# A change to a kernel

A Trainium2 kernel in raw Bass. Each change is traced through the code before it is run; then its result is given, and at the end why.

## The inputs

From the reference program:

~~~python
kernel_name = 'mk_macaron_d2_jaxref_r4_a7f0a1'
~~~

The reference program's inputs, by name, type and shape:

~~~text
L0_attn_x: float32 [4, 1024, 256]
L0_attn_Wq: float32 [256, 256]
L0_attn_bq: float32 [256]
L0_attn_Wk: float32 [256, 256]
L0_attn_bk: float32 [256]
L0_attn_Wv: float32 [256, 256]
L0_attn_bv: float32 [256]
L0_attn_Wo: float32 [256, 256]
L0_attn_bo: float32 [256]
L0_ffn_w_gate: int32 [768, 256]
L0_ffn_w_up: int32 [768, 256]
L0_ffn_w_down: int32 [256, 768]
L1_attn_Wq: float32 [256, 256]
L1_attn_Wk: float32 [256, 256]
L1_attn_Wv: float32 [256, 256]
L1_attn_Wo: float32 [256, 256]
L1_attn_bo: float32 [256]
L1_ffn_w1: float32 [256, 1024]
L1_ffn_b1: float32 [1024]
L1_ffn_w2: float32 [1024, 256]
L1_ffn_b2: float32 [256]
~~~

## The kernel

This version passes the check below. Parts that the changes do not touch are left out, as marked.

~~~python
from contextlib import ExitStack
import concourse.bass as bass
from concourse import mybir
F32 = mybir.dt.float32
F32R = mybir.dt.float32r
BF16 = mybir.dt.bfloat16
F16 = mybir.dt.float16
I32 = mybir.dt.int32
ALU = mybir.AluOpType
ACT = mybir.ActivationFunctionType
AX = mybir.AxisListType
P = 128
B, S, D = 4, 1024, 256
H, HD = 16, 16
TILES = B * S // P
CT = 4
CHUNK = CT * P
CHUNKS = TILES // CT
KD = D // P
# ... lines 20 to 26 left out
GH = 4
# ... lines 28 to 92 left out
def alloc_front(nc, E, ctx, name):
    def sb(n, shape, dt):
        return ctx.enter_context(nc.sbuf_tensor(f"{name}_{n}", shape, dt))
    E.mean, E.rstd = sb("ln_mean", [P, TILES], F32), sb("ln_rstd", [P, TILES], F32)
    E.ln_a, E.ln_b, E.ln_c = (sb(f"ln_{n}", [P, TILES], F32) for n in "abc")
    E.std = sb("ln_std", [P, TILES], F32)
    E.xn = sb("xn", [P, 2, CT, D], F32)
    E.xt = [sb(f"xt_{n}", [P, 2, KD, CHUNK], F32R) for n in ("hi", "lo")]
    E.counts = sb("counts", [1, 4], F32)
# ... lines 102 to 104 left out
def norm_variance(v, E, step, var, at, n=0):
    me, ve, mo, vo = (E.stats[:, at, i] for i in (1, 2, 4, 5))
    a, b, c = E.ln_a[:, at], E.ln_b[:, at], E.ln_c[:, at]
    before = n
    def chain(ins):
        nonlocal n
        n += 1
        ins.then_inc(step, 1)
# ... lines 113 to 117 left out
    v.scalar_tensor_tensor(out=b, in0=c, scalar=0.25, in1=a, op0=ALU.mult, op1=ALU.add).then_inc(var, 1)
# ... lines 119 to 123 left out
def norm_rstd(v, E, step, std, at, n):
    a, b, c = E.ln_a[:, at], E.ln_b[:, at], E.ln_c[:, at]
    def chain(ins):
        nonlocal n
        n += 1
        ins.then_inc(step, 1)
# ... lines 130 to 136 left out
def norm_root(act, E, var, std, at):
    act.wait_ge(var, 1)
    act.activation(E.std[:, at], E.ln_b[:, at], ACT.Sqrt).then_inc(std, 1)
# ... lines 140 to 142 left out
def normalise(v, E, c, par, s, rows=None):
    for t in range(CT):
        at = bass.ds((c if rows is None else rows) * CT + t, 1)
        ins = v.tensor_scalar(E.xn[:, par, t:t + 1, :], E.x[:, at, :], E.mean[:, at], E.rstd[:, at],
                              ALU.subtract, ALU.mult)
    ins.then_inc(s["xn_ready"], 1)
def turn(pe, E, T, c, par, s, first=False, ready=None):
    pe.wait_ge(s["xn_ready"], c + 1 if ready is None else ready)
    if not first:
        pe.wait_ge(s["hi_ready"], c * KD)
        pe.wait_ge(s["lo_ready"], c * KD)
    for k in range(KD):
        for t in range(CT):
            mm = pe.transpose(T[:, k, t * P:(t + 1) * P], E.xn[:, par, t, k * P:(k + 1) * P], E.ident[:, :])
        mm.then_inc(s["turned"], 1)
def part_hi(act, E, T, c, par, s):
    for k in range(KD):
        act.wait_ge(s["turned"], c * KD + k + 1)
        act.activation(E.xt[0][:, par, k, :], T[:, k, :], ACT.Copy).then_inc(s["hi_ready"], 1)
def part_lo(v, E, T, c, par, s):
    for k in range(KD):
        v.wait_ge(s["hi_ready"], c * KD + k + 1)
        v.tensor_tensor(E.xt[1][:, par, k, :], T[:, k, :], E.xt[0][:, par, k, :].bitcast(F32),
                        ALU.subtract).then_inc(s["lo_ready"], 1)
def new_semaphore(nc, E, name):
    sem = nc.alloc_semaphore(name)
    E.semaphores.append(sem)
    return sem
def semaphores(nc, E, name, *names):
    return {n: new_semaphore(nc, E, f"{name}_{n}") for n in names}
def clear_semaphores(nc, E):
    nc.clear_and_free_semaphores(E.semaphores)
    nc.all_engine_barrier()
    E.semaphores = []
def statistics(v, E, c):
    for t in range(CT):
        ins = v.bn_stats(E.stats[:, bass.ds(c * CT + t, 1), :], E.x[:, bass.ds(c * CT + t, 1), :])
    return ins
class Split:
    def __init__(self, nc, E, ctx, name, jobs, tables=()):
        self.jobs, self.name, self.tables = jobs, name, tables
        self.tables_in = new_semaphore(nc, E, f"{name}_tables_in")
        self.landed = [new_semaphore(nc, E, f"{name}_in{i}") for i in range(len(jobs))]
        self.raw, self.value = [], []
        for i, (_, _, k, n, whole) in enumerate(jobs):
            self.raw.append(ctx.enter_context(nc.sbuf_tensor(f"{name}_raw{i}", [P, k, n], I32 if whole else F32)))
            self.value.append(ctx.enter_context(nc.sbuf_tensor(f"{name}_value{i}", [P, k, n], F32)) if whole else self.raw[i])
    def load(self, sp, i):
        _, src, k, n, _ = self.jobs[i]
        sp.dma_start(self.raw[i][:, :, :], src.rearrange("(k p) n -> p k n", p=P)).then_inc(self.landed[i], 16)
    def hi(self, eng, i):
        return eng.tensor_copy(self.jobs[i][0][0][:, :, :], self.value[i][:, :, :])
    def lo(self, eng, i, at=slice(None)):
        hi, lo = self.jobs[i][0]
        return eng.tensor_tensor(lo[:, at, :], self.value[i][:, at, :], hi[:, at, :].bitcast(F32), ALU.subtract)
def load_stage(nc, E, name, jobs, late, small, x_dram=None, ident=None):
    with ExitStack() as ctx:
        s = semaphores(nc, E, name, "x", "small", "cast", "hi", "hi_scalar", "peaks", "peak", "peak_all", "next_step", "next_var",
                       "next_std", "ident", "xn_ready", "turned", "hi_ready", "lo_ready")
        split = Split(nc, E, ctx, name, jobs)
        peaks = ctx.enter_context(nc.sbuf_tensor(f"{name}_peaks", [P, len(jobs)], F32))
        peak = ctx.enter_context(nc.sbuf_tensor(f"{name}_peak", [P, 1], F32))
        peak_all = ctx.enter_context(nc.sbuf_tensor(f"{name}_peak_all", [P, 1], F32))
# ... lines 206 to 212 stand in the diff
                sp.dma_start(E.ident[:, :], ident).then_inc(s["ident"], 16)
            for i in range(len(jobs)):
                split.load(sp, i)
            for tile, src in small:
                sp.dma_start(tile, src).then_inc(s["small"], 16)
            for c, landed in enumerate(x_in):
                sp.dma_start(E.x[:, c * CT:(c + 1) * CT, :],
                             x_dram[c * CHUNK:(c + 1) * CHUNK, :].rearrange("(t p) f -> p t f", p=P)).then_inc(landed, 16)
            for i in range(len(late.jobs)):
                late.load(sp, i)
            for tile, src in late.tables:
                sp.dma_start(tile, src).then_inc(late.tables_in, 16)
            sp.wait_ge(s["small"], 16 * len(small))
        @block.tensor
        def _(pe):
            if ident is not None:
                pe.wait_ge(s["ident"], 16)
            turn(pe, E, T, 0, 0, s, True)
        @block.scalar
        def _(act):
            def front():
                norm_root(act, E, s["next_var"], s["next_std"], NEXT)
                part_hi(act, E, T, 0, 0, s)
            if not integer:
                front()
            for i in range(len(jobs)):
                act.wait_ge(split.landed[i], 16)
                if integer:
                    act.activation(split.value[i][:, :, :], split.raw[i][:, :, :], ACT.Copy).then_inc(s["cast"], 1)
                elif i == 1:
                    act.activation(jobs[i][0][0][:, :, :], split.value[i][:, :, :], ACT.Copy).then_inc(s["hi_scalar"], 1)
            if integer:
                front()
        @block.vector
        def _(v):
# ... lines 248 to 251 left out
            if not integer:
                front()
                part_lo(v, E, T, 0, 0, s)
                v.wait_ge(split.landed[0], 16)
# ... lines 256 to 268 left out
            for c, landed in enumerate(x_in):
                v.wait_ge(landed, 16)
                last = statistics(v, E, c)
                if c == 0:
                    last.then_inc(s["next_step"], 1)
                    v.wait_ge(s["next_step"], 1)
# ... lines 275 to 282 left out
        def _(p):
            for i in range(0 if integer else 1, len(jobs)):
                if integer:
                    p.wait_ge(s["hi"], i + 1)
                else:
                    p.wait_ge(s["hi_scalar"], 1)
                split.lo(p, i, slice(None) if integer else slice(0, jobs[i][2] // 2))
            if integer:
                p.wait_ge(s["peak"], 1)
                p.partition_all_reduce(peak_all[:, :], peak[:, :], P, bass.bass_isa.ReduceOp.max).then_inc(s["peak_all"], 1)
def ffn_stage(nc, E, name, gated, out_dram=None, late=None, follow=False):
    F = (HID0 if gated else HID1) // P
    with ExitStack() as ctx:
        def sb(n, shape, dt):
            return ctx.enter_context(nc.sbuf_tensor(f"{name}_{n}", shape, dt))
        h = sb("h", [P, 2, CHUNK], F32)
        h_parts = [sb(f"h_{n}", [P, 2, CHUNK], F32R) for n in ("hi", "lo")]
        gate_act = sb("gate_act", [P, 2, CHUNK], F32) if gated else None
        xb = None if gated else sb("xb", [P, 2, CT, D], F32)
        up_ps = ctx.enter_context(nc.psum_tensor(f"{name}_up", [P, 2, 2 if gated else 1, CHUNK], F32))
        acc = ctx.enter_context(nc.psum_tensor(f"{name}_acc", [P, CT, D], F32))
        T = ctx.enter_context(nc.psum_tensor(f"{name}_T", [P, KD, CHUNK], F32))
# ... lines 305 to 311 stand in the diff
            def path(whole):
                def up(c, par, f, first):
                    if f == 0:
                        pe.wait_ge(s["hi_ready"], c * KD + KD)
                        pe.wait_ge(s["lo_ready"], c * KD + KD)
                    if not first or f >= 2:
                        pe.wait_ge(used, c * F + f - 1)
                    cols = slice(f * P, (f + 1) * P)
                    for g, w in enumerate(E.w_up):
                        for k in range(KD):
                            mm = three_pass(pe, up_ps[:, f % 2, g, :], pair(w, slice(None), k, cols),
                                            pair(E.xt, slice(None), par, k, slice(None)), k == 0, k == KD - 1,
                                            whole=0 if whole else None)
                        mm.then_inc(s["up_ready"] if g == len(E.w_up) - 1 else s["gate_done"], 1)
                def down(c, f, first):
                    pe.wait_ge(s["h_hi"], c * F + f + 1)
                    pe.wait_ge(s["h_lo"], c * F + f + 1)
                    for t in range(CT):
                        if f == 0 and t % 2 == 0 and not first:
                            pe.wait_ge(s["x_new"], c * 2 - 1 + t // 2)
                        mm = three_pass(pe, acc[:, t, :], pair(h_parts, slice(None), f % 2, slice(t * P, (t + 1) * P)),
# ... lines 333 to 355 left out
        def _(act):
            norm_root(act, E, s["ln_var"], s["ln_std"], ALL)
            def body(c, par, use, first, last):
                for f in range(F):
                    act.wait_ge(s["gate_done"] if gated else s["up_ready"], c * F + f + 1)
                    if gated:
                        if not first or f >= 2:
                            act.wait_ge(s["h_ready"], c * F + f - 1)
                        act.activation(gate_act[:, f % 2, :], up_ps[:, f % 2, 0, :], ACT.Silu,
                                       scale=DEQ).then_inc(s["gate_ready"], 1)
                    else:
                        if not first or f >= 2:
                            act.wait_ge(s["h_lo"], c * F + f - 1)
                        act.activation(h[:, f % 2, :], up_ps[:, f % 2, 0, :], ACT.Gelu,
                                       bias=E.b1[:, f:f + 1]).then_inc(s["h_ready"], 1)
                    act.wait_ge(s["h_ready"], c * F + f + 1)
                    if not first or f >= 2:
                        act.wait_ge(s["down_done"], c * F + f - 1)
                    act.activation(h_parts[0][:, f % 2, :], h[:, f % 2, :], ACT.Copy).then_inc(s["h_hi"], 1)
                    if f == 1 and follow and last:
                        norm_root(act, E, s["next_var"], s["next_std"], NEXT)
                    if f == 3 and (follow or not last):
                        part_hi(act, E, T, c + 1, 1 - par, s)
            each_chunk(act, body)
        @block.gpsimd
        def _(p):
            def add_bias(c, par):
                for t in range(CT):
                    ins = p.tensor_tensor(xb[:, par, t:t + 1, :], E.x[:, bass.ds(c * CT + t, 1), :],
                                          E.b2_half[:, :].unsqueeze(1), ALU.add)
                ins.then_inc(s["xb_ready"], 1)
            if not gated:
                add_bias(0, 0)
            def body(c, par, use, first, last):
                if not (gated or last):
                    if not first:
                        p.wait_ge(s["x_new"], c * 2)
                    add_bias(c + 1, 1 - par)
            if late is not None:
                for i in range(len(late.jobs)):
                    p.wait_ge(late.landed[i], 16)
                    late.hi(p, i).then_inc(s["late_hi"], 1)
                    p.wait_ge(s["late_hi"], i + 1)
                    late.lo(p, i).then_inc(s["late_lo"], 1)
                    p.wait_ge(s["late_lo"], i + 1)
            if not gated:
                each_chunk(p, body)
        @block.vector
        def _(v):
# ... lines 405 to 407 left out
            def finish(c, par, halves=(0, 1)):
                for q in halves:
# ... lines 410 to 413 left out
                    at = bass.ds(c * CT + 2 * q, 2)
                    v.scalar_tensor_tensor(out=E.x[:, at, :], in0=acc[:, 2 * q:2 * q + 2, :],
                                           scalar=0.5 * DEQ if gated else 0.5,
                                           in1=E.x[:, at, :] if gated else xb[:, par, 2 * q:2 * q + 2, :],
                                           op0=ALU.mult, op1=ALU.add).then_inc(s["x_new"], 1)
            def measure(c):
                if out_dram is None:
                    v.wait_ge(s["x_new"], c * 2 + 2)
                    statistics(v, E, c)
            def body(c, par, use, first, last):
                if not last:
                    if not first:
                        v.wait_ge(s["turned"], c * KD)
                    normalise(v, E, c + 1, 1 - par, s)
                for f in range(F):
                    if gated:
# ... lines 430 to 433 left out
                        v.scalar_tensor_tensor(out=h[:, f % 2, :], in0=up_ps[:, f % 2, 1, :], scalar=DEQ,
                                               in1=gate_act[:, f % 2, :], op0=ALU.mult, op1=ALU.mult).then_inc(s["h_ready"], 1)
# ... lines 436 to 448 left out
                    if f == 1 and follow and last:
                        norm_rstd(v, E, s["next_step"], s["next_std"], NEXT, n)
                        v.wait_ge(s["turned"], c * KD)
# ... lines 452 to 457 left out
        if late is not None and late.tables:
            @block.sync
            def _(sp):
                sp.wait_ge(late.tables_in, 16 * len(late.tables))
        if out_dram is not None:
            @block.sync
            def _(sp):
                def body(c, par, use, first, last):
                    sp.wait_ge(s["x_new"], c * 2 + 2)
                    sp.dma_start(out_dram[bass.ds(c * CHUNK, CHUNK), :].rearrange("(t p) f -> p t f", p=P),
                                 E.x[:, bass.ds(c * CT, CT), :]).then_inc(s["stored"], 16)
                each_chunk(sp, body)
                sp.wait_ge(s["stored"], 16 * CHUNKS)
def qkv_stage(nc, E, name, rope):
    QK = 2 * KD
    with ExitStack() as ctx:
        def sb(n, shape, dt):
            return ctx.enter_context(nc.sbuf_tensor(f"{name}_{n}", shape, dt))
        qf = sb("qf", [P, QK, CHUNK], F32) if rope else None
        raw = sb("raw", [P, QK, CHUNK], F32) if rope else None
        swapped = sb("swapped", [P, CHUNK], F32) if rope else None
        cos_part = sb("cos_part", [P, 2, CHUNK], F32) if rope else None
        parts = sb("parts", [P, 2, QK, PARTS, CHUNK], F32R)
# ... lines 481 to 486 left out
            peak_product = sb("peak_product", [1, 1], F32)
        T = ctx.enter_context(nc.psum_tensor(f"{name}_T", [P, KD, CHUNK], F32))
        qk_ps = ctx.enter_context(nc.psum_tensor(f"{name}_qk", [P, QK, CHUNK], F32))
        v_ps = ctx.enter_context(nc.psum_tensor(f"{name}_v", [P, CT, D], F32))
        s = semaphores(nc, E, name, "ln_step", "ln_var", "ln_std", "xn_ready", "turned", "hi_ready", "lo_ready",
                       "qk_ready", "raw_ready", "swap_ready", "cos_ready", "sin_ready", "rope_ready", "p1_ready",
                       "p2_ready", "v_ready", "vt_ready", "peaks_ready", "top_ready",
                       "peak_ready", "peak_all", "peak_product")
# ... lines 495 to 501 stand in the diff
        def _(pe):
            def body(c, par, use, last):
                first = opening(c)
                pe.wait_ge(s["hi_ready"], c * KD + KD)
                pe.wait_ge(s["lo_ready"], c * KD + KD)
                for i in range(QK):
                    w, half = (E.wq, E.wk)[i // KD], i % KD
                    if not first:
                        pe.wait_ge(taken, c * QK + i + 1 - QK)
                    for k in range(KD):
                        mm = three_pass(pe, qk_ps[:, i, :], pair(w, slice(None), k, slice(half * P, (half + 1) * P)),
                                        pair(E.xt, slice(None), par, k, slice(None)), k == 0, k == KD - 1)
                    mm.then_inc(s["qk_ready"], 1)
                if not last:
                    turn(pe, E, T, c + 1, 1 - par, s)
                for t in range(CT):
                    if t % 2 == 0 and not first:
                        pe.wait_ge(s["vt_ready"], c * 2 - 1 + t // 2)
                    for k in range(KD):
                        mm = three_pass(pe, v_ps[:, t, :], pair(E.xt, slice(None), par, k, slice(t * P, (t + 1) * P)),
                                        pair(E.wv, slice(None), k, slice(None)), k == 0, k == KD - 1)
                    if t % 2:
                        mm.then_inc(s["v_ready"], 1)
            each_chunk_lagged(pe, body)
# ... lines 526 to 545 left out
        def store_v(eng, c, par, use):
            if not (isinstance(use, int) and use == 0):
                eng.wait_ge(v_out[par], use * 16)
            for q in range(2):
                eng.wait_ge(s["v_ready"], c * 2 + q + 1)
                dst, src = vt[:, par, 2 * q:2 * q + 2, :], v_ps[:, 2 * q:2 * q + 2, :]
                if rope:
                    ins = eng.activation(dst, src, ACT.Copy)
                else:
                    ins = eng.tensor_tensor(dst, src, E.bv[:, :].unsqueeze(1).to_broadcast([P, 2, D]), ALU.add)
                ins.then_inc(s["vt_ready"], 1)
        @block.scalar
        def _(act):
            norm_root(act, E, s["ln_var"], s["ln_std"], ALL)
            def parts_free(c, par, use, i):
                if i == 0 and not (isinstance(use, int) and use == 0):
                    act.wait_ge(parts_out[par], use * (16 * QK))
            def read(c, par, use, i):
                n = c * QK + i
                act.wait_ge(s["qk_ready"], n + 1)
                if rope:
                    if not opening(c):
                        act.wait_ge(s["rope_ready"], n + 1 - QK)
                    act.activation(raw[:, i, :], qk_ps[:, i, :], ACT.Copy,
                                   scale=1.0 / HD if i < KD else 1.0).then_inc(s["raw_ready"], 1)
                else:
                    parts_free(c, par, use, i)
                    act.activation(parts[:, par, i, 0, :], qk_ps[:, i, :], ACT.Identity,
                                   bias=E.b_qk[:, i:i + 1]).then_inc(s["p1_ready"], 1)
            def first_part(c, par, use, i):
                parts_free(c, par, use, i)
                act.wait_ge(s["rope_ready"], c * QK + i + 1)
                act.activation(parts[:, par, i, 0, :], qf[:, i, :], ACT.Copy).then_inc(s["p1_ready"], 1)
            def step(tile, one):
                if tile:
                    read(*tile)
                    c, par, _, i = tile
                    if i == QK - 1 and not (isinstance(c, int) and c == CHUNKS - 1):
                        part_hi(act, E, T, c + 1, 1 - par, s)
                if one and rope:
                    first_part(*one)
            def finish(c, par, use):
                if rope:
                    store_v(act, c, par, use)
            each_tile(act, step, finish=finish)
        @block.gpsimd
        def _(p):
            def times_cos(c, par, use, i):
                n = c * QK + i
                p.wait_ge(s["raw_ready"], n + 1)
                if not (opening(c) and i < 2):
                    p.wait_ge(s["rope_ready"], n - 1)
                p.tensor_tensor(cos_part[:, i % 2, :], raw[:, i, :], E.cos[:, par, :], ALU.mult).then_inc(s["cos_ready"], 1)
            def rest_part(c, par, use, i):
                p.wait_ge(s["p1_ready"], c * QK + i + 1)
                p.tensor_tensor(parts[:, par, i, 1, :], qf[:, i, :], parts[:, par, i, 0, :].bitcast(F32),
                                ALU.subtract).then_inc(s["p2_ready"], 1)
            def step(tile, one):
                if tile:
                    times_cos(*tile)
                if one:
                    rest_part(*one)
            if rope:
                each_tile(p, step)
                p.wait_ge(s["peak_ready"], 1)
                p.partition_all_reduce(peak_all[:, :], peak[:, :], P, bass.bass_isa.ReduceOp.max).then_inc(s["peak_all"], 1)
        @block.vector
        def _(v):
# ... lines 614 to 616 left out
            def rotate(tile, one):
# ... lines 618 to 625 left out
                if tile:
                    v.stream_shuffle(swapped[:, :], raw[:, i, :], [j ^ 1 for j in range(32)]).then_inc(s["swap_ready"], 1)
                    v.wait_ge(s["swap_ready"], n + 1)
                    v.tensor_tensor(swapped[:, :], swapped[:, :], E.sin[:, par, :], ALU.mult).then_inc(s["sin_ready"], 1)
# ... lines 630 to 633 left out
                    v.tensor_tensor(qf[:, i, :], swapped[:, :], cos_part[:, i % 2, :], ALU.add).then_inc(s["rope_ready"], 1)
# ... lines 635 to 644 left out
            def start(c, par, use, last):
                if not last:
                    if not opening(c):
                        v.wait_ge(s["turned"], c * KD)
# ... lines 649 to 663 left out
            if rope:
# ... lines 665 to 668 left out
                v.tensor_tensor(peak_product[:, :], peak_all[0:1, 0:1], peak_all[0:1, 1:2], ALU.mult).then_inc(s["peak_product"], 1)
# ... lines 670 to 672 left out
        def _(sp):
            def body(c, par, use, last):
                for i in range(QK):
                    sp.wait_ge(s["p2_ready"], c * QK + i + 1)
                    half = i % KD
                    dst = (E.q_dram, E.k_dram)[i // KD][:, half * P:(half + 1) * P, bass.ds(c * CHUNK, CHUNK)]
                    sp.dma_start(dst.rearrange("g p n -> p g n"), parts[:, par, i, :, :].bitcast(F32)).then_inc(parts_out[par], 16)
                sp.wait_ge(s["vt_ready"], c * 2 + 2)
                sp.dma_start(E.v_dram[bass.ds(c * CHUNK, CHUNK), :].rearrange("(t p) f -> p t f", p=P),
                             vt[:, par, :, :]).then_inc(v_out[par], 16)
            each_chunk_lagged(sp, body)
            for par in range(2):
                sp.wait_ge(parts_out[par], 16 * QK * CHUNKS // 2)
                sp.wait_ge(v_out[par], 16 * CHUNKS // 2)
# ... lines 687 to 690 left out
class Plan:
    def __init__(self, masked, below, slack):
# ... lines 693 to 722 left out
        at = [(at_u[a], ("unit", a)) for a in range(self.NU)]
# ... lines 724 to 762 left out
def alloc_outputs(nc, E, ctx, name, kinds):
    def sb(n, shape):
        return ctx.enter_context(nc.sbuf_tensor(f"{name}_{n}", shape, F32))
    E.kinds = kinds
    E.o_t = sb("o_t", [P, KD, B * S])
    E.sums = sb("sums", [P, kinds, P])
    if kinds == 2:
        E.total, E.total_inv, E.share, E.share_inv, E.w_all, E.w_add = (sb(n, [P, P]) for n in
                                                                        ("total", "total_inv", "share", "share_inv", "w_all", "w_add"))
    E.weights = sb("weights", [P, kinds, P])
# ... lines 773 to 779 stand in the diff
    p.wait_ge(n["stored1"], 16 * GROUPS * (b + 1))
    rows = E.o_dram[b].rearrange("g (j r) s -> (g j) r s", r=VW)
    for kind in range(E.kinds):
        p.dma_start(E.sums[:, kind, :], rows[:, HD + kind, :].rearrange("h (c t) -> h c t", t=P)).then_inc(n["sums_in"], 16)
    for k in range(KD):
        p.dma_start(E.o_t[:, k, b * S:(b + 1) * S], rows[k * H // KD:(k + 1) * H // KD, 0:HD, :]).then_inc(n["o_in"], 16)
def total_sums(p, E, b):
    n = E.o_sem
    p.wait_ge(n["sums_in"], 2 * 16 * (b + 1))
    p.tensor_tensor(E.total[:, :], E.sums[:, 0, :], E.sums[:, 1, :], ALU.add).then_inc(n["total"], 1)
def invert_totals(v, E, b):
    n = E.o_sem
    if E.kinds == 1:
        v.wait_ge(n["sums_in"], 16 * (b + 1))
        if b:
            v.wait_ge(n["weights_out"], 16 * b)
        v.reciprocal(E.weights[:, 0, :], E.sums[:, 0, :]).then_inc(n["weights"], 1)
        return
    v.wait_ge(n["total"], b + 1)
    v.reciprocal(E.total_inv[:, :], E.total[:, :]).then_inc(n["total_inv"], 1)
def shares(p, E, b):
    n = E.o_sem
    p.wait_ge(n["total_inv"], b + 1)
    p.tensor_tensor(E.share[:, :], E.sums[:, 0, :], E.total_inv[:, :], ALU.mult).then_inc(n["step"], 1)
    p.wait_ge(n["step"], 4 * b + 1)
    p.tensor_scalar(E.share[:, :], E.share[:, :], CLIP, None, ALU.max).then_inc(n["share"], 1)
    p.tensor_scalar(E.w_all[:, :], E.total_inv[:, :], 1.0 - LAMBDA, None, ALU.mult).then_inc(n["step"], 1)
    p.wait_ge(n["step"], 4 * b + 2)
    if b:
        p.wait_ge(n["weights_out"], 16 * b)
    p.tensor_tensor(E.weights[:, 1, :], E.w_all[:, :], E.sums[:, 1, :], ALU.mult).then_inc(n["step"], 1)
def invert_shares(v, E, b):
    n = E.o_sem
    v.wait_ge(n["share"], b + 1)
    v.reciprocal(E.share_inv[:, :], E.share[:, :]).then_inc(n["share_inv"], 1)
def store_weights(p, E, b):
    n = E.o_sem
    if E.kinds == 2:
        p.wait_ge(n["share_inv"], b + 1)
        p.wait_ge(n["step"], 4 * b + 3)
        p.tensor_tensor(E.w_add[:, :], E.share_inv[:, :], E.w_all[:, :], ALU.mult).then_inc(n["step"], 1)
        p.wait_ge(n["step"], 4 * b + 4)
# ... lines 822 to 834 stand in the diff
    rest = E.o_t[:, :, c * CHUNK:(c + 1) * CHUNK]
    p.wait_ge(n["wide_in"], 16 * KD * E.kinds * (c + 1))
    p.wait_ge(n["o_in"], 16 * KD * (b + 1))
    if E.kinds == 1:
        p.tensor_tensor(rest, rest, E.wide[:, 0, :, :], ALU.mult).then_inc(n["normal"], 1)
        p.wait_ge(n["normal"], c + 1)
        return
    if c == 0:
        p.wait_ge(n["first_in"], 16 * B)
    p.tensor_tensor(rest, rest, E.wide[:, 0, :, :], ALU.mult).then_inc(n["product"], 1)
    p.wait_ge(n["product"], 3 * c + 1)
    for k in range(KD):
        p.tensor_scalar(E.wide[:, 1, k, :], E.wide[:, 1, k, :], E.v_first[:, b, k:k + 1], None, ALU.mult).then_inc(n["product"], 1)
        p.wait_ge(n["product"], 3 * c + 2 + k)
    p.tensor_tensor(rest, rest, E.wide[:, 1, :, :], ALU.add).then_inc(n["normal"], 1)
    p.wait_ge(n["normal"], c + 1)
def attention_stage(nc, E, name, causal):
    UROWS = GH * 4
    with ExitStack() as ctx:
        def sb(n, shape, dt):
            return ctx.enter_context(nc.sbuf_tensor(f"{name}_{n}", shape, dt))
        def ps(n, shape):
            return ctx.enter_context(nc.psum_tensor(f"{name}_{n}", shape, F32))
        q_st = sb("q_st", [P, SETS, KC, PAIRS, 512], F32R)
        k_st = sb("k_st", [P, SETS, PAIRS, S], F32R)
        ones = sb("ones", [MROWS, P], F32)
        v_raw = sb("v_raw", [P, 2, QT, GH * HD], F32)
# ... lines 862 to 868 left out
        o_sb = sb("o_sb", [P, KC, 512], F32)
        key_mask = sb("key_mask", [P, QT, GH], F32)
        s_max = ps("s_max", [P, MBUFS, 2, 512])
        s_exp = ps("s_exp", [P, RING, 512])
        o_ps = ps("o_ps", [P, 512])
        s = semaphores(nc, E, name, "v_ready", "sa_ready", "max_done", "nm_ready", "m_copied", "m_step", "m_ready", "st_ready",
                       "exp_done", "pv_done", "o_copied", "constants", "nm_zero", "ones_set", "ones_in", "pads", "biased")
        staged = [new_semaphore(nc, E, f"{name}_staged{i}") for i in range(SETS)]
        staged_second = [new_semaphore(nc, E, f"{name}_staged_second{i}") for i in range(SETS)]
# ... lines 878 to 884 stand in the diff
        fills = [(v_st[:, :, :, :, :], 0.0), (key_mask[:, :, :], 1.0), (zeros[:, :], 0.0),
                 (v_st[:, :, :, :, HD:HD + 1], 1.0)]
        if not causal:
            fills += [(key_mask[0:1, 0, :], 0.0), (v_st[0:1, :, 0, :, HD:HD + 1], 0.0), (v_st[0:1, :, 0, :, HD + 1:HD + 2], 1.0)]
        FILLS = len(fills)
        general = Plan(causal, False, 4 / 16)
        below = Plan(True, True, 6 / 16) if causal else None
        def choose(eng, path):
            if not causal:
# ... lines 894 to 900 left out
        @block.sync
        def _(sp):
            sp.wait_ge(s["ones_set"], 1)
            for slot in range(2):
                dst = k_st[(slot + 1) * HALF - MROWS:(slot + 1) * HALF, :, :, :].rearrange("o a b (c n) -> o (a b c) n", n=P)
                sp.dma_start(dst.bitcast(F32), ones[:, :].unsqueeze(1).to_broadcast([MROWS, SETS * PAIRS * (S // P), P])).then_inc(s["ones_in"], 16)
            def path(plan):
                NS = plan.NS
                def stage(it):
                    heads = slice(it.hg * GH * HD, (it.hg + 1) * GH * HD)
# ... lines 911 to 923 left out
                def stage_v(it):
                    src = E.v_dram[bass.ds(it.b * S, S), it.hg * GH * HD:(it.hg + 1) * GH * HD]
                    sp.dma_start(v_raw[:, it.par, :, :], src.rearrange("(t p) f -> p t f", p=P)).then_inc(v_in[it.par], 16)
                def put_max(it, qc):
                    sp.wait_ge(s["m_ready"], it.n(2, qc + 1))
# ... lines 929 to 942 left out
                def body(it, first, last):
                    left = ITERS - 1 - it.r if isinstance(it.k, int) else SETS
                    put_max(it, 1)
                    if left >= 2 and not first:
                        sp.wait_ge(s["st_ready"], plan.pieces(it, 0, 0))
                        stage(it.ahead(2))
                    if left >= 2:
                        sp.wait_ge(s["v_ready"], it.n(1, 1))
# ... lines 951 to 956 left out
        def _(pe):
            def path(plan):
                NS, NU = plan.NS, plan.NU
# ... lines 960 to 963 left out
                def max_unit(it, a):
# ... lines 965 to 974 left out
                    for pr in range(pairs.start, pairs.stop):
# ... lines 976 to 980 left out
                        if masked:
                            k0 = keys - P if plan.below else 0
                            at = S + kc * 512 + k0 - qt * P
# ... lines 984 to 1000 left out
                def scores(it, step, j, first):
# ... lines 1002 to 1015 left out
                    if masked:
                        q1 = q0 + P if plan.below else 512
                        at = S + qc * 512 + q0 - kt * P
# ... lines 1019 to 1064 left out
        def _(act):
# ... lines 1066 to 1107 left out
        def _(v):
            v.memset(neg_max[:, :], 0.0).then_inc(s["nm_zero"], 1)
            v.wait_ge(s["nm_zero"], 1)
            def path(plan):
                NS, NU = plan.NS, plan.NU
                def max_unit(it, a):
# ... lines 1114 to 1117 left out
                    if a == plan.end[qc]:
# ... lines 1119 to 1121 left out
                        if not (it.start and qc == 0):
                            v.wait_ge(s["st_ready"], turned(it, qc))
                        v.tensor_reduce(neg_max[:, rows], maxes[:, qc, :, :, :, 0:chunks].rearrange("p s a t c -> p (s a t) c"),
                                        AX.X, ALU.max, negate=True).then_inc(s["nm_ready"], 1)
                def turned(it, qc):
# ... lines 1127 to 1149 left out
        def _(p):
# ... lines 1151 to 1163 left out
            def path(plan):
                NS = plan.NS
                def split_max(it, qc):
# ... lines 1167 to 1176 left out
                    p.tensor_tensor(hi, m_turned[:, :], zeros[:, :], ALU.add).then_inc(s["m_step"], 1)
                    p.wait_ge(s["m_step"], it.n(2, qc + 1))
                    p.tensor_tensor(lo, m_turned[:, :], hi.bitcast(F32), ALU.subtract).then_inc(s["m_ready"], 1)
                def put_values(it, used):
# ... lines 1181 to 1183 left out
                    p.tensor_tensor(v_st[:, it.par, :, :, 0:HD], v_raw[:, it.par, :, :].rearrange("p t (j d) -> p t j d", d=HD),
                                    key_mask[:, :, :].unsqueeze(3).to_broadcast([P, QT, GH, HD]), ALU.mult).then_inc(s["v_ready"], 1)
# ... lines 1186 to 1188 left out
                def add_bias(c):
                    at = slice(c * CT, (c + 1) * CT)
                    p.tensor_tensor(E.x[:, at, :], E.x[:, at, :], E.bo[:, :].unsqueeze(1).to_broadcast([P, CT, D]),
                                    ALU.add).then_inc(s["biased"], 1)
# ... lines 1193 to 1195 left out
                def body(it, first, last):
# ... lines 1197 to 1199 left out
                        store(it.ahead(-1), 1)
                    if not last:
                        put_values(it.ahead(1), not first)
                    if b < 0:
                        add_bias(2 * it.hg)
                    elif it.hg == 1 and not causal:
                        total_sums(p, E, b)
                    elif it.hg == 2:
# ... lines 1208 to 1214 stand in the diff
                    if b < 0:
                        add_bias(2 * it.hg + 1)
                    elif it.hg == 0:
                        fetch_outputs(p, E, b, False)
# ... lines 1219 to 1225 stand in the diff
                    for b in range(B):
                        p.dma_start(E.v_first[:, b, :], E.v_dram[b * S:b * S + 1, :].rearrange("o (k f) -> f o k", f=P),
                                    allow_slow_non_contiguous=True)\
                            .then_inc(E.o_sem["first_in"], 16)
                each_iteration(p, body)
                store(It(0, ITERS - 1), 1)
            choose(p, path)
def out_stage(nc, E, name):
# ... lines 1234 to 1243 stand in the diff
                pe.wait_ge(E.o_sem["normal"], c + 1)
                if c >= 2:
                    pe.wait_ge(s["x_new"], 2 * (c - 1))
                for t in range(CT):
                    for k in range(KD):
                        at = (c * CT + t) * P
                        mm = pe.matmul(acc[:, c % 2, t, :], E.o_t[:, k, at:at + P], E.wo[:, k, :], start=k == 0, stop=k == KD - 1)
# ... lines 1251 to 1262 stand in the diff
                    at = slice(c * CT + 2 * q, c * CT + 2 * q + 2)
                    v.tensor_tensor(E.x[:, at, :], acc[:, c % 2, 2 * q:2 * q + 2, :], E.x[:, at, :], ALU.add).then_inc(s["x_new"], 1)
                v.wait_ge(s["x_new"], c * 2 + 2)
                measured = statistics(v, E, c)
                if c == 0:
# ... lines 1268 to 1279 stand in the diff
        @block.gpsimd
        def _(p):
            fetch_outputs(p, E, LAST, True)
            if E.kinds == 2:
# ... lines 1284 to 1292 stand in the diff
    with ExitStack() as ctx:
        def sb(n, shape, dt):
            return ctx.enter_context(nc.sbuf_tensor(n, shape, dt))
        E.q_dram = nc.dram_tensor("q_parts", [PARTS, D, B * S], F32)
        E.k_dram = nc.dram_tensor("k_parts", [PARTS, D, B * S], F32)
        E.v_dram = nc.dram_tensor("v_rows", [B * S, D], F32)
        E.o_dram = nc.dram_tensor("attention_rows", [B, GROUPS, P, S], F32)
        E.w_dram = nc.dram_tensor("attention_weights", [B, 2, H, S], F32)
        E.x = sb("x", [P, TILES, D], F32)
        E.stats = sb("stats", [P, TILES, 6], F32)
        E.ident = sb("ident", [P, P], F32)
        E.whole = sb("whole", [1, 1], I32)
        def parts(stack, n, k, cols):
            return [stack.enter_context(nc.sbuf_tensor(f"{n}_{x}", [P, k, cols], F32R)) for x in ("hi", "lo")]
        with ExitStack() as layer:
            gate, up = parts(layer, "w_gate", KD, HID0), parts(layer, "w_up", KD, HID0)
            E.w_up, E.w_down = (gate, up), parts(layer, "w_down", HID0 // P, D)
            E.wo = layer.enter_context(nc.sbuf_tensor("w0o", [P, KD, D], F32))
            b_raw = layer.enter_context(nc.sbuf_tensor("b_raw", [P, 2 * KD], F32))
            E.b_qk = layer.enter_context(nc.sbuf_tensor("b_qk", [P, 2 * KD], F32))
            E.bv = layer.enter_context(nc.sbuf_tensor("bv", [P, D], F32))
# ... lines 1314 to 1441 left out
~~~

## The check

Each version is built for the chip and then run in the instruction-level simulator with its race detector on. The run must end, and the outputs must be finite and agree with the reference within bounds. A version can fail by a data race, a semaphore race, a deadlock, NaN or inf, wrong values, a read of memory that it has not written, or a refusal by the build. The simulator fills memory that was never written with NaN and refuses most reads of bytes that still belong to an earlier tile.

## Change 1, to the kernel above

~~~diff
--- before.py
+++ after.py
@@ -206,7 +206,7 @@
         x_in = [new_semaphore(nc, E, f"{name}_x{c}") for c in range(CHUNKS)] if x_dram is not None else []
         integer = jobs[0][4]
         T = ctx.enter_context(nc.psum_tensor(f"{name}_T", [P, KD, CHUNK], F32))
-        block = ctx.enter_context(nc.Block())
+        block = ctx.enter_context(nc.Block(no_gpsimd_drain=True))
         @block.sync
         def _(sp):
             if ident is not None:
@@ -305,7 +305,7 @@
         s = semaphores(nc, E, name, "ln_step", "ln_var", "ln_std", "next_step", "next_var", "next_std", "xn_ready", "turned", "hi_ready", "lo_ready",
                        "up_ready", "gate_done", "gate_ready", "h_ready", "h_hi", "h_lo", "down_done", "x_new", "xb_ready",
                        "stored", "late_hi", "late_lo")
-        block = ctx.enter_context(nc.Block())
+        block = ctx.enter_context(nc.Block(no_gpsimd_drain=True))
         used = s["h_ready"]
         @block.tensor
         def _(pe):
@@ -495,7 +495,7 @@
         parts_out = [new_semaphore(nc, E, f"{name}_parts_out{i}") for i in range(2)]
         v_out = [new_semaphore(nc, E, f"{name}_v_out{i}") for i in range(2)]
         taken = s["raw_ready"] if rope else s["p2_ready"]
-        block = ctx.enter_context(nc.Block())
+        block = ctx.enter_context(nc.Block(no_gpsimd_drain=True))
         def opening(c):
             return isinstance(c, int) and c == 0
         @block.tensor
@@ -773,7 +773,7 @@
     E.wide = sb("wide", [P, kinds, KD, CHUNK])
     E.v_first = sb("v_first", [P, B, KD]) if kinds == 2 else None
     E.o_sem = semaphores(nc, E, name, "stored0", "stored1", "sums_in", "o_in", "total", "total_inv", "share", "share_inv", "step",
-                         "weights", "weights_out", "wide_in", "first_in", "product", "normal")
+                         "weights", "weights_out", "wide_in", "last_in0", "last_in1", "first_in", "product", "normal")
 def fetch_outputs(p, E, b, last):
     n = E.o_sem
     p.wait_ge(n["stored0"], 16 * (GROUPS * (b + 1) + (0 if last else 1)))
@@ -822,13 +822,13 @@
         p.tensor_tensor(E.weights[:, 0, :], E.w_add[:, :], E.w_all[:, :], ALU.add).then_inc(n["weights"], 1)
     p.wait_ge(n["weights"], b + 1)
     p.dma_start(E.w_dram[b, 0:E.kinds].rearrange("n h (c t) -> (h c) n t", t=P), E.weights[:, :, :]).then_inc(n["weights_out"], 16)
-def spread_weights(p, E, b, half):
+def spread_weights(p, E, b, half, wide, landed):
     n = E.o_sem
     p.wait_ge(n["weights_out"], 16 * (b + 1))
     for kind in range(E.kinds):
         for k in range(KD):
             heads = E.w_dram[b, kind, k * H // KD:(k + 1) * H // KD, half * CHUNK:(half + 1) * CHUNK]
-            p.dma_start(E.wide[:, kind, k, :], heads.unsqueeze(1).to_broadcast([H // KD, HD, CHUNK])).then_inc(n["wide_in"], 16)
+            p.dma_start(wide[:, kind, k, :], heads.unsqueeze(1).to_broadcast([H // KD, HD, CHUNK])).then_inc(landed, 16)
 def normalise_outputs(p, E, b, half):
     n, c = E.o_sem, 2 * b + half
     PER = 4
@@ -878,7 +878,7 @@
         v_in = [new_semaphore(nc, E, f"{name}_v_in{i}") for i in range(2)]
         o_stored = [E.o_sem["stored0"], E.o_sem["stored1"]]
         m_in = [new_semaphore(nc, E, f"{name}_m_in{i}") for i in range(KC)]
-        block = ctx.enter_context(nc.Block())
+        block = ctx.enter_context(nc.Block(no_gpsimd_drain=True))
         SECOND_DMAS = 2 * len(PARTS_Q)
         STAGE_DMAS = SECOND_DMAS + 2 * len(PARTS_K)
         M_DMAS = 2 * MROWS
@@ -1208,7 +1208,7 @@
                         store_weights(p, E, b)
                     elif it.hg == 3:
                         normalise_outputs(p, E, b, 0)
-                        spread_weights(p, E, b, 1)
+                        spread_weights(p, E, b, 1, E.wide, E.o_sem["wide_in"])
                     store(it, 0)
                     if not last:
                         split_max(it.ahead(1), 0)
@@ -1219,7 +1219,7 @@
                     elif it.hg == 1 and not causal:
                         shares(p, E, b)
                     elif it.hg == 2:
-                        spread_weights(p, E, b, 0)
+                        spread_weights(p, E, b, 0, E.wide, E.o_sem["wide_in"])
                     elif it.hg == 3:
                         normalise_outputs(p, E, b, 1)
                 if not causal:
@@ -1234,10 +1234,11 @@
     with ExitStack() as ctx:
         acc = ctx.enter_context(nc.psum_tensor(f"{name}_acc", [P, 2, CT, D], F32))
         T = ctx.enter_context(nc.psum_tensor(f"{name}_T", [P, KD, CHUNK], F32))
-        s = semaphores(nc, E, name, "turned", "hi_ready", "lo_ready", "out_done", "x_new", "xn_ready", "next_step", "next_var", "next_std")
-        block = ctx.enter_context(nc.Block())
+        wide_last = ctx.enter_context(nc.sbuf_tensor(f"{name}_wide_last", [P, E.kinds, KD, CHUNK], F32))
+        s = semaphores(nc, E, name, "scaled", "turned", "hi_ready", "lo_ready", "out_done", "x_new", "xn_ready", "next_step", "next_var", "next_std")
+        block = ctx.enter_context(nc.Block(no_gpsimd_drain=True))
         LAST = B - 1
-        TURN_AT = 5
+        TURN_AT = 6
         @block.tensor
         def _(pe):
             for c in range(CHUNKS):
@@ -1251,12 +1252,33 @@
                 mm.then_inc(s["out_done"], 1)
                 if c == TURN_AT:
                     turn(pe, E, T, 0, 0, s, True)
+        @block.sync
+        def _(sp):
+            spread_weights(sp, E, LAST, 0, E.wide, E.o_sem["last_in0"])
         @block.scalar
         def _(act):
             norm_root(act, E, s["next_var"], s["next_std"], NEXT)
+            spread_weights(act, E, LAST, 1, wide_last, E.o_sem["last_in1"])
             part_hi(act, E, T, 0, 0, s)
         @block.vector
         def _(v):
+            def normalise_last(half):
+                n = E.o_sem
+                wide = (E.wide, wide_last)[half]
+                v.wait_ge(n["o_in"], 16 * KD * B)
+                v.wait_ge(n[f"last_in{half}"], 16 * KD * E.kinds)
+                at = slice(LAST * S + half * CHUNK, LAST * S + (half + 1) * CHUNK)
+                rest = E.o_t[:, :, at]
+                if E.kinds == 1:
+                    v.tensor_tensor(rest, rest, wide[:, 0, :, :], ALU.mult).then_inc(n["normal"], 1)
+                    return
+                v.tensor_tensor(rest, rest, wide[:, 0, :, :], ALU.mult).then_inc(s["scaled"], 1)
+                v.wait_ge(s["scaled"], half + 1)
+                for k in range(KD):
+                    ins = v.scalar_tensor_tensor(out=E.o_t[:, k, at], in0=wide[:, 1, k, :], scalar=E.v_first[:, LAST, k:k + 1],
+                                                 in1=E.o_t[:, k, at], op0=ALU.mult, op1=ALU.add)
+                ins.then_inc(n["normal"], 1)
+            invert_totals(v, E, LAST)
             for c in range(CHUNKS):
                 v.wait_ge(s["out_done"], c + 1)
                 for q in range(2):
@@ -1268,12 +1290,14 @@
                     measured.then_inc(s["next_step"], 1)
                     v.wait_ge(s["next_step"], 1)
                     n = norm_variance(v, E, s["next_step"], s["next_var"], NEXT, 1)
+                if c == 0 and E.kinds == 2:
+                    invert_shares(v, E, LAST)
                 if c == 1:
-                    invert_totals(v, E, LAST)
                     norm_rstd(v, E, s["next_step"], s["next_std"], NEXT, n)
-                if c == 2:
-                    if E.kinds == 2:
-                        invert_shares(v, E, LAST)
+                if c == 3:
+                    normalise_last(0)
+                if c == 4:
+                    normalise_last(1)
                     normalise(v, E, 0, 0, s)
                 if c == TURN_AT:
                     part_lo(v, E, T, 0, 0, s)
@@ -1284,9 +1308,6 @@
                 total_sums(p, E, LAST)
                 shares(p, E, LAST)
             store_weights(p, E, LAST)
-            for half in range(2):
-                spread_weights(p, E, LAST, half)
-                normalise_outputs(p, E, LAST, half)
 def program(nc, io, out_dram):
     E = Env()
     E.semaphores = []
~~~

### Trace

1. The diff in order.
- Six stages, from `load_stage` through `out_stage`: `nc.Block()` becomes `nc.Block(no_gpsimd_drain=True)`.
- `alloc_outputs`: semaphores `last_in0`, `last_in1` added.
- `spread_weights`: target tile and semaphore become parameters. The attention calls pass `E.wide` and `wide_in`.
- `out_stage`: new SBUF tile `wide_last` [128, kinds, 2, 512] fp32, new semaphore `scaled`, `TURN_AT` 5 to 6.
- New sync body spreads half 0 into `E.wide`; the scalar queue spreads half 1 into `wide_last`.
- Vector gets `normalise_last` at c = 3 and c = 4. `invert_totals` moves before the loop, `invert_shares` to c = 0, `normalise` to c = 4.
- GpSimd loses the last two `spread_weights`/`normalise_outputs`.

2. The drain flag, DMAs first. Can a GpSimd DMA outlive its stage and meet reused memory? The attention's `store` calls feed `stored0`/`stored1`; the closing `store(It(0, ITERS - 1), 1)` feeds `stored1`. In `out_stage`, `fetch_outputs(p, E, LAST, True)` waits for `stored0` at 16·GROUPS·4, and `stored1` likewise. Everything that writes `wide_last`, which may sit on freed attention bytes, comes after `weights_out` 64, which follows those waits in GpSimd's program. The fetches into `E.sums` and `E.o_t` are counted by `sums_in` and `o_in`. The printed DMAs are waited for by count.

3. The drain flag, compute. In `load_stage` GpSimd runs `split.lo(p, i, ...)` with no `then_inc`, and the following FFN's TensorE may read those low parts. In the integer path `partition_all_reduce(...).then_inc(s["peak_all"], 1)` follows, but in the float path nothing does. What orders the write now? Only what remains at the block's end. An all-engine barrier, where one is made, consists of a drain and wait on each of the five engines, so it would cover compute even if a separate GpSimd drain were dropped. Whether the block's exit keeps such a barrier is not in the printed lines, and the Trainium skill does not say what the flag omits. This stays a residual risk, not a shown fault. Other stage-end GpSimd work includes the FFN's `late.lo`, which waits on `late_lo`, and the rotary stage's, which ends in `peak_all`.

4. `E.wide` reuse for b = 3, half 0. Earlier reader: `normalise_outputs(p, E, 2, 1)` in the attention, c = 5, ending `p.wait_ge(n["normal"], c + 1)`, so 6. GpSimd later issues the weights DMA that takes `weights_out` from 48 to 64. Sync waits `16 * (b + 1)` = 64 before it writes. Write after read is ordered. The count cannot reach 64 early: for kinds 2, `shares` waits 48 before the new weights; for kinds 1, `invert_totals` waits `16 * b` = 48.

5. `last_in0` and `last_in1`. Each gets kinds·KD DMAs of 16: 64 with kinds 2, 32 with kinds 1. Vector waits `16 * KD * E.kinds`, the full total, so no partial completion can satisfy it. Each semaphore has a single issuing queue. The `wide_in` count stops at b = 2 and nobody waits for more.

6. Legality of the moved DMAs. They are plain fp32 copies with no cast or accumulation, so a hardware queue may issue them. The source repeats through `to_broadcast`, which is allowed for a source. The destination names each element once.

7. `normalise_last(0)`, kinds 2: waits `o_in` 16·2·4 = 128, all eight fetches. `E.o_t` columns 3072 to 3583 are multiplied in place by `wide[:, 0]`, `scaled` becomes 1, then the wait for `half + 1` = 1. Two `scalar_tensor_tensor` instructions read `wide[:, 1, k, :]`, a [128, 1] scalar and `E.o_t[:, k, at]`. All start at partition 0 and are fp32 in SBUF: legal. The second raises `normal` to 7. Does that cover k = 0? Vector is a strict FIFO and the two are disjoint, as with the loop in `normalise`, where only the last increments. Half 1 takes `scaled` to 2 and `normal` to 8. The arithmetic is the removed one: o·w0 + w1·v_first.

8. `E.v_first` is read on Vector, where no `first_in` wait exists. GpSimd waited `first_in` 16·B at c = 0 in `normalise_outputs`, and afterwards issued the last `o_in` DMAs and the weights DMA. Vector waits for `o_in` 128, so the order reaches it by that chain.

9. Deadlock run. Vector starts with `invert_totals`: needs `total` 4 (kinds 2), from GpSimd after the fetch, independent of Vector. c = 0: `out_done` 1 needs `normal` 1, already given. `norm_variance` raises `next_var`; `invert_shares` waits `share` 4, which GpSimd gives after `total_inv`. c = 1: `norm_rstd` waits `next_std`; scalar runs `norm_root` before its spread, so `weights_out` does not block it. c = 3: `last_in0` needs the weights, which need `share_inv` from c = 0. TensorE c = 5 needs `normal` 6 and `x_new` 8, chunks 0 to 3, given before `normalise_last(0)`.

10. TensorE c = 6: `normal` 7 from c = 3 and `x_new` 10, chunk 4, are available. It increments `out_done` to 7, then `turn` needs `xn_ready` 1, from `normalise` at c = 4. Scalar's `part_hi` follows its spread and sees `turned` 1 and 2. Vector at c = 6 runs `part_lo` after `out_done` 7. TensorE c = 7 needs `normal` 8, from c = 4, and `x_new` 12, chunk 5. No cycle. For kinds 1, `invert_totals` waits `sums_in` 64 and the same order holds.

11. Names and space. The nested `n = E.o_sem` is local to `normalise_last`, so the outer `n` that `norm_rstd` uses survives. `wide_last` is at most 2·2·512·4 = 8,192 bytes per partition in a stage whose predecessor's large buffers belong to an exited context; the total cannot be formed. PSUM is unchanged: four banks for `acc`, two for `T`. Three more semaphores stand against the 256 on the core, of which some are reserved.

12. `normalise` at c = 4 reads `E.x` chunk 0, finished at c = 0, and `E.rstd` from c = 1. Its consumer moved from c = 5 to 6, in step.

13. Weighing: the riskiest new accesses are sync's write into `E.wide`, closed by `p.wait_ge(n["normal"], c + 1)` ahead of the `weights_out` DMA, and Vector's reads, closed by `v.wait_ge(n[f"last_in{half}"], 16 * KD * E.kinds)`. What remains is the uncounted float-path `split.lo` under the drain flag, which would be a data race if the exit left GpSimd unordered. The forecast is a pass, with that as the main doubt.

Verdict before the run: it passes the check (chance of passing: 73 in 100).

### Result

The version failed with a data race.

~~~text
RaceCondition: Single-core race (core 0)
WRITE(ffn1a_h_lo) without proper synchronization with prior op READ(load1_raw1) which is Pool instruction #258, but this WRITE is only synchronized with Pool instructions through #257.
Prior Instruction I-16680 :  PL TensorTensor wait:S[load1_hi_scalar]>=1 out=[dt.float32r@w2_lo_set:[[2048, 128], [1, 1024]]] in=[dt.float32@load1_raw1_set:[[2048, 128], [1, 1024]], dt.float32@w2_hi_set:[[2048, 128], [1, 1024]]] op=AluOpType.subtract 
Current Instruction I-17935 : DVE TensorTensor wait:S[ffn1a_h_hi]>=1 out=[dt.float32r@ffn1a_h_lo_set:[[1024, 128], [1, 512]]] in=[dt.float32@ffn1a_h_set:[[1024, 128], [1, 512]], dt.float32@ffn1a_h_hi_set:[[1024, 128], [1, 512]]] op=AluOpType.subtract  update:S[ffn1a_h_lo]++1
~~~

## Trying a fix

Step 3 of the trace names this fault as its residual doubt. Pool #258, waiting on `load1_hi_scalar`, is its uncounted `split.lo`; the I-17935 write to `ffn1a_h_lo` reuses the bytes of `load1_raw1` and knows Pool only through #257. A repair must count that completion, or drain GpSimd, without a further semaphore; the integer path's `split.lo` needs it too.

~~~diff
--- before.py
+++ after.py
@@ -198,5 +198,5 @@
 def load_stage(nc, E, name, jobs, late, small, x_dram=None, ident=None):
     with ExitStack() as ctx:
-        s = semaphores(nc, E, name, "x", "small", "cast", "hi", "hi_scalar", "peaks", "peak", "peak_all", "next_step", "next_var",
+        s = semaphores(nc, E, name, "lo", "small", "cast", "hi", "hi_scalar", "peaks", "peak", "peak_all", "next_step", "next_var",
                        "next_std", "ident", "xn_ready", "turned", "hi_ready", "lo_ready")
         split = Split(nc, E, ctx, name, jobs)
@@ -287,8 +287,9 @@
                 else:
                     p.wait_ge(s["hi_scalar"], 1)
-                split.lo(p, i, slice(None) if integer else slice(0, jobs[i][2] // 2))
+                split.lo(p, i, slice(None) if integer else slice(0, jobs[i][2] // 2)).then_inc(s["lo"], 1)
             if integer:
                 p.wait_ge(s["peak"], 1)
                 p.partition_all_reduce(peak_all[:, :], peak[:, :], P, bass.bass_isa.ReduceOp.max).then_inc(s["peak_all"], 1)
+            p.wait_ge(s["lo"], len(jobs) if integer else len(jobs) - 1)
 def ffn_stage(nc, E, name, gated, out_dram=None, late=None, follow=False):
     F = (HID0 if gated else HID1) // P
~~~

GpSimd now waits for every `split.lo` of its loop: all jobs in the integer path, all but job 0 in the float path. The reads of `load1_raw1` and writes of `w2_lo` are then complete before the block ends, if its exit still synchronises GpSimd. The name `x`, which no printed line uses, becomes `lo`, so the semaphore total is unchanged. A left-out use of `x`, or a second uncounted stage end, is the remaining risk; a pass is likelier. Chance of passing: 79 in 100.

The patched version passed the check.

The pass confirms that counting `split.lo` on `lo`, waited for by GpSimd itself, removes the race with all five flags kept; the patched version was not run on a chip. It cures the fault and gives up no part of the change. That `x` was free was a guess at left-out lines, borne out by the build. That the integer path "needs it too" is unproven: no run tested that count alone, and `peak_all` follows there. That the repair "must" do without a further semaphore is unproven as well: no printed line or message shows that none was left.

## Why change 1 failed

The rule, from the message, the flag's name and the passing run: without the drain, the block's exit does not prove the last Pool instruction complete, but it does pass on a completion that GpSimd has waited for. The Trainium skill's PSUM page agrees in kind: a completion signal is an increment attached to the producing instruction, or one put on a drain. Before the change, the plain `nc.Block()` exit protected these lines. On a chip the accesses would likewise lack a completion signal, but the printed lines do not show what the flag leaves, and the FFN write comes late; harm is unclear, not run.

The trace in hindsight. Step 3 found the right instruction and left it as "a residual risk, not a shown fault". It leaned on an all-engine barrier that "consists of a drain and wait on each of the five engines" and so would cover compute, while granting that the printed lines do not show one at the block's exit. The flag's name says that GpSimd's drain goes, so the forecast of a pass had nothing printed under it at this point. The run shows the inference to be false here: what the exit keeps did not cover the uncounted Pool instruction. Step 13 then called the accesses in `out_stage` the riskiest new ones, though closed, and kept this one as the main doubt. The patched version shows that the exit still orders GpSimd once GpSimd has waited for its own work.

The trace also looked only for a reader of the low parts. Step 2 asked whether memory is reused, but for DMAs alone. The same question put to compute leads to `self.raw.append(ctx.enter_context(...))`: `split.lo` reads a tile released at the stage's end, and `ffn_stage` then allocates `h_parts`. Those printed lines showed a candidate for reuse, and no increment on the reader.

Step 1 miscounts: the diff changes `nc.Block()` in five functions, `load_stage`, `ffn_stage`, `qkv_stage`, `attention_stage` and `out_stage`, not in six. Of the deciding steps on the moved work, 4, 5, 7 and 10 hold, and the patched version keeps that `out_stage` work, so they stand in the simulator.

To carry over. When a change drops the GpSimd drain at a block's exit, list the Pool compute instructions of each such block whose completion nothing waits for, whether by their own increment or by that of a later Pool instruction, and check their outputs against the next stage's reads and writes, and the freed tiles they read against its writes.
